# A change to a kernel

A Trainium2 kernel in Tile for eight cores. Each change is traced through the code before it is run; then its result is given, and at the end why.

## The inputs

From the reference program:

~~~python
kernel_name = 'mk_conv_preact_d2_conv_nchw16_9132c0'
~~~

The reference program's inputs, by name, type and shape, before any split over the cores:

~~~text
x: bfloat16 [4, 16, 256, 256]
L0_conv_conv_w: bfloat16 [400, 16, 3, 3]
L0_conv_conv_b: bfloat16 [400]
L1_conv_base_weight: bfloat16 [16, 16, 9, 9]
L1_conv_spline_weight: bfloat16 [16, 16, 9, 9, 8]
L1_conv_spline_scaler: bfloat16 [16, 16, 9, 9]
L1_conv_bias_weight: bfloat16 [16]
~~~

## The kernel

This version passes the check below.

~~~python
import ml_dtypes
import numpy as np
import concourse.bass as bass
from concourse import libnrt, mybir
from concourse.kernels.custom_comms.mesh import tile_mesh_allgather_device
BF = mybir.dt.bfloat16
F16 = mybir.dt.float16
F32 = mybir.dt.float32
ALU = mybir.AluOpType
ACT = mybir.ActivationFunctionType
AX = mybir.AxisListType
RING = [0, 1, 2, 3, 5, 6, 7, 8]
U_GROUPS = [
    [(6, 1, 3), (11, 2, 2), (16, 1, 3)],
    [(0, 1, 5), (5, 5, 3)],
    [(20, 1, 5), (9, 5, 3)],
]
PITCH = 260
WROWS = 136
G8 = [list(range(8))]
SCALE = 1.0 / 256.0
PL = 66 * 256
TW = 488
def input_shard_spec():
    return {"x": (("core_a", "core_b"), None, None, None)}
def _tables():
    p = np.arange(128)
    sel = np.zeros((128, 2, 32), np.float32)
    for r in range(2):
        sel[p, r, 16 * r + p % 16] = SCALE
    ca = p // 8
    cj = p % 16
    a1 = (ca[:, None] // 2 == ca[None, :] // 2) / 16.0
    a1j = (ca[:, None] // 2 == cj[None, :] // 2) / 16.0
    a2 = (cj[:, None] // 2 == cj[None, :] // 2) / 16.0
    mats = np.concatenate([a1, a1j, a2], axis=1).astype(np.float32)
    ul = [u0 + us * k for grp in U_GROUPS for (u0, us, n) in grp for k in range(n)]
    perm = np.zeros((100, 4, 24, 16), np.float32)
    for pp in range(100):
        for i in range(4):
            c, u = 4 * i + pp // 25, pp % 25
            for k, uu in enumerate(ul):
                perm[pp, i, k, c] = float(u == uu) - float(u == 12)
    tab = np.zeros((8, 128, TW), np.float32)
    hf = p // 64
    f = (p // 16) % 4
    dd = np.array([0, 2, 1, 3])[f]
    z = 1.5 - f
    a = np.abs(np.abs(z) - 2)
    g0 = np.maximum(2 - a, 0) ** 3 - 4 * np.maximum(1 - a, 0) ** 3
    gm0 = g0 * (z >= 0)
    for core in range(8):
        h = core & 1
        t = tab[core]
        for k in range(8):
            t[:, k] = 0.5 if k // 2 == core // 2 else 0.0
        m0 = np.where(hf == 0, float(h == 1), 1.0)
        m1 = np.where(hf == 1, float(h == 0), 1.0)
        t[:, 8], t[:, 9] = m0, m1
        t[:, 10], t[:, 11] = g0 * (1 - m0), g0 * (1 - m1)
        t[:, 12], t[:, 13] = gm0 * (1 - m0), gm0 * (1 - m1)
        t[:, 14] = np.where((hf == 0) & (dd == 0) & (h == 0), 0.0, 1.0)
        t[:, 15] = np.where((hf == 1) & (dd == 3) & (h == 1), 0.0, 1.0)
        t[:, 16] = np.where((p // 16) % 2 == 0, float(h == 1), float(h == 0))
        t[:, 17] = 1.5 - f
        t[:, 18] = (f - 1.5) / 2.5
        t[:, 19], t[:, 20] = g0, gm0
        for s in range(4):
            t[:, 25 + s] = dd == s
    tab[:, :, 40:104] = sel.reshape(128, 64)
    tab[:, :, 104:488] = mats
    return perm.reshape(100, 4 * 384).astype(ml_dtypes.bfloat16), tab
def kernel(tc, ins, outs):
    nc = tc.nc
    x, out = ins["x"], outs[0]
    cw, cb = ins["L0_conv_conv_w"], ins["L0_conv_conv_b"]
    bw, sw = ins["L1_conv_base_weight"], ins["L1_conv_spline_weight"]
    sc, bias = ins["L1_conv_spline_scaler"], ins["L1_conv_bias_weight"]
    perm_np, tab_np = _tables()
    perm_d = nc.inline_tensor(perm_np, name="perm_tab")
    tab_d = nc.inline_tensor(tab_np, name="core_tab")
    xwh = nc.dram_tensor("x_halo", [16, 2, 5 * PITCH], BF)
    xjd = nc.dram_tensor("x_rows", [2, 16, 64, 256], BF)
    xw = nc.dram_tensor("xw_pad", [16, WROWS, PITCH], BF)
    x1d = nc.dram_tensor("x1_rows", [2, 16, 66, 256], BF)
    wspl_d = nc.dram_tensor("w_spline", [2, 4, 16, 144], F16)
    wbase_d = nc.dram_tensor("w_base", [16, 144], F16)
    gath = nc.dram_tensor("gath_rows", [4, 16, 256, 256], BF)
    pid = nc.sync.partition_id()
    h128 = (pid % 2) * 128
    pida = nc.scalar.partition_id()
    h128a = (pida % 2) * 128
    ctx = tc.sbuf_pool(name="const", bufs=1)
    const = ctx.__enter__()
    tab = const.tile([128, TW], F32, name="tab")
    mats = tab[:, 104:488]
    sel = const.tile([128, 2, 32], BF, name="sel")
    bias_p = const.tile([128, 1], F32, name="bias_p")
    bias_b = const.tile([128, 1], BF, name="bias_b")
    w1 = const.tile([128, 384], BF, name="w1")
    w2 = const.tile([128, 128], BF, name="w2")
    xj = const.tile([128, 8, 2, 256], BF, name="xj")
    xc = const.tile([128, 8, 2, 256], BF, name="xc")
    xh = const.tile([32, 256], BF, name="xh")
    xch = const.tile([32, 256], BF, name="xch")
    x1 = const.tile([128, 8, 2, 256], BF, name="x1")
    x1h = const.tile([32, 256], BF, name="x1h")
    st2 = const.tile([128, 8, 6], F32, name="st2")
    wt = const.tile([128, 2, 4, 3, 32], F16, name="wt")
    ws = const.tile([128, 3, 32], F16, name="ws")
    eps1 = const.tile([128, 1], F32, name="eps1")
    warm = const.tile([128, 1], F32, name="warm")
    nc.vector.memset(eps1[:], 1e-5)
    nc.scalar.activation(warm[:], eps1[:], ACT.Sqrt)
    with tc.sbuf_pool(name="init", bufs=1) as ini, tc.psum_pool(name="psi", bufs=1) as psi:
        xa = ini.tile([128, 16, 512], BF, name="xa")
        xs = x[0].rearrange("c (s r) w -> (c s) (r w)", s=8)
        for k in range(4):
            nc.sync.dma_start(xa[:, 4 * k:4 * k + 4, :].rearrange("p a b -> p (a b)"), xs[:, 2048 * k:2048 * (k + 1)])
        xo = ini.tile([128, 16, 256], BF, name="xo")
        own = x[0, :, bass.ds(h128, 128), :]
        nc.sync.dma_start(xo[:], own.rearrange("c (s r) w -> c s r w", s=8))
        hl = ini.tile([32, 5, 256], BF, name="hl")
        nc.sync.dma_start(hl[:].rearrange("p r w -> p (r w)"), bass.AP(x, 125 * 256, [[256, 2], [65536, 16], [1, 1280]]))
        nc.scalar.dma_start(tab[:], tab_d[bass.ds(pida, 1), :, :].rearrange("a p k -> (a p) k"))
        wn = ini.tile([100, 4, 144], BF, name="wn")
        wr = ini.tile([100, 4, 145], BF, name="wr")
        bn = ini.tile([100, 4, 1], BF, name="bn")
        perm = ini.tile([100, 4, 384], BF, name="perm")
        nc.scalar.dma_start(wn[:], bass.AP(cw, 0, [[144, 100], [14400, 4], [1, 144]]))
        nc.scalar.dma_start(perm[:].rearrange("p i m -> p (i m)"), perm_d[:, :])
        nc.gpsimd.dma_start(bn[:], bass.AP(cb, 0, [[1, 100], [100, 4], [1, 1]]))
        for r in range(2):
            src = x[0, :, bass.ds(h128a, 128), :]
            src = bass.AP(src.tensor, src.offset + r * 256, [[65536, 16], [512, 64], [1, 256]])
            nc.scalar.dma_start(xjd[r, :, :, :], src)
        nc.gpsimd.tensor_copy(sel[:].rearrange("p a b -> p (a b)"), tab[:, 40:104])
        wv = wn[:].rearrange("p i (c k) -> p i k c", k=9)
        rv = wr[:, :, 0:144].rearrange("p i (k c) -> p i k c", k=9)
        for a_, b_, n in ((0, 0, 4), (4, 5, 4), (8, 4, 1)):
            for i in range(4):
                nc.gpsimd.tensor_copy(rv[:, i, a_:a_ + n, :], wv[:, i, b_:b_ + n, :])
        nc.gpsimd.tensor_copy(wr[:, :, 144:145], bn[:])
        pw1 = psi.tile([128, 384], F32, name="pw1")
        pw2 = psi.tile([128, 128], F32, name="pw2")
        nc.gpsimd.memset(w2[:], 0.0)
        for i in range(4):
            nc.tensor.matmul(pw1[:], lhsT=wr[:, i, 0:128], rhs=perm[:, i, :], start=(i == 0), stop=(i == 3))
        for t in range(3):
            for i in range(4):
                nc.tensor.matmul(pw2[32 * t:32 * t + 17, :], lhsT=wr[:, i, 128:145], rhs=perm[:, i, 128 * t:128 * t + 128], start=(i == 0), stop=(i == 3))
        nc.scalar.copy(w1[:], pw1[:])
        for t in range(3):
            nc.scalar.copy(w2[32 * t:32 * t + 17, :], pw2[32 * t:32 * t + 17, :])
        st = ini.tile([128, 16, 6], F32, name="st")
        for k in range(16):
            nc.vector.bn_stats(st[:, k, :], xa[:, k, :])
        mv = ini.tile([128, 2], F32, name="mv")
        nc.vector.bn_aggr(mv[:], st[:].rearrange("p a b -> p (a b)"))
        me = ini.tile([128, 2], F32, name="me")
        nc.vector.tensor_copy(me[:, 0:1], mv[:, 0:1])
        nc.vector.scalar_tensor_tensor(me[:, 1:2], mv[:, 0:1], mv[:, 0:1], mv[:, 1:2], ALU.mult, ALU.add)
        pm = psi.tile([128, 2, 2], F32, name="pm")
        nc.tensor.matmul(pm[:, 0, :], lhsT=mats[:, 0:128], rhs=me[:], start=True, stop=True)
        nc.tensor.matmul(pm[:, 1, :], lhsT=mats[:, 128:256], rhs=me[:], start=True, stop=True)
        gs = ini.tile([128, 2, 2], F32, name="gs")
        nc.vector.tensor_copy(gs[:], pm[:])
        va = ini.tile([128, 2], F32, name="va")
        nc.vector.tensor_mul(va[:], gs[:, :, 0], gs[:, :, 0])
        nc.vector.tensor_sub(va[:], gs[:, :, 1], va[:])
        sd = ini.tile([128, 2], F32, name="sd")
        nc.scalar.activation(sd[:], va[:], ACT.Sqrt, bias=eps1[:])
        rs = ini.tile([128, 2], F32, name="rs")
        nc.vector.reciprocal(rs[:], sd[:])
        nb = ini.tile([128, 2], F32, name="nb")
        nc.vector.scalar_tensor_tensor(nb[:], gs[:, :, 0], -1.0, rs[:], ALU.mult, ALU.mult)
        xn = ini.tile([128, 16, PITCH], BF, name="xn")
        nc.gpsimd.memset(xn[:, :, 0:2], 0.0)
        nc.gpsimd.memset(xn[:, :, 258:260], 0.0)
        hn = ini.tile([32, 5, PITCH], BF, name="hn")
        nc.gpsimd.memset(hn[:], 0.0)
        hm = ini.tile([32, 4, PITCH], BF, name="hm")
        nc.gpsimd.memset(hm[:], 0.0)
        nc.vector.tensor_scalar(xn[:, :, 2:258], xo[:], rs[:, 0:1], nb[:, 0:1], ALU.mult, ALU.add)
        nc.sync.dma_start(xw[:, 4:132, :].rearrange("c (s r) w -> c s (r w)", s=8), xn[:].rearrange("p r w -> p (r w)"))
        hs = ini.tile([32, 2], F32, name="hs")
        nc.vector.tensor_mul(hs[:, 0:1], rs[0:32, 1:2], tab[0:32, 16:17])
        nc.vector.tensor_mul(hs[:, 1:2], nb[0:32, 1:2], tab[0:32, 16:17])
        nc.vector.tensor_scalar(hm[:, :, 2:258], hl[:, 1:5, :], hs[:, 0:1], hs[:, 1:2], ALU.mult, ALU.add)
        for s_ in range(2):
            nc.sync.dma_start(
                bass.AP(xw, (2 if s_ == 0 else 132) * PITCH, [[WROWS * PITCH, 16], [1, (2 + s_) * PITCH]]),
                hm[16 * s_:16 * s_ + 16, s_:2 * s_ + 2, :].rearrange("p r w -> p (r w)"))
        nc.gpsimd.tensor_scalar(hn[:, :, 2:258], hl[:], rs[0:32, 1:2], nb[0:32, 1:2], ALU.mult, ALU.add)
        nc.gpsimd.dma_start(xwh[:, :, :].rearrange("c s m -> s c m"), hn[:].rearrange("p r w -> p (r w)"))
        nc.gpsimd.tensor_copy(xh[:], hl[:, 2, :])
        for j in range(4):
            nc.gpsimd.dma_start(xj[32 * j:32 * j + 32, :, :, :].rearrange("p g q w -> p g (q w)"), bass.AP(xjd, j * 512, [[16384, 32], [2048, 8], [1, 512]]))
        cs = ini.tile([128, 2], F32, name="cs")
        nc.vector.tensor_scalar(cs[:, 0:1], rs[:, 1:2], SCALE, None, ALU.mult)
        nc.vector.tensor_scalar(cs[:, 1:2], nb[:, 1:2], SCALE, None, ALU.mult)
        nc.gpsimd.tensor_scalar(xch[:], xh[:], cs[0:32, 0:1], cs[0:32, 1:2], ALU.mult, ALU.add)
        for g in range(8):
            nc.gpsimd.tensor_scalar(xc[:, g].rearrange("p b c -> p (b c)"), xj[:, g].rearrange("p b c -> p (b c)"), cs[:, 0:1], cs[:, 1:2], ALU.mult, ALU.add)
        swt = ini.tile([128, 2, 9, 72], BF, name="swt")
        sct = ini.tile([128, 2, 9, 9], BF, name="sct")
        bwt = ini.tile([128, 2, 9, 9], BF, name="bwt")
        for oo in range(2):
            nc.gpsimd.dma_start(swt[:, oo].rearrange("p k n -> p (k n)"), bass.AP(sw, oo * 10368, [[648, 16], [20736, 8], [1, 648]]))
            nc.gpsimd.dma_start(sct[:, oo].rearrange("p k n -> p (k n)"), bass.AP(sc, oo * 1296, [[81, 16], [2592, 8], [1, 81]]))
            nc.gpsimd.dma_start(bwt[:, oo].rearrange("p k n -> p (k n)"), bass.AP(bw, oo * 1296, [[81, 16], [2592, 8], [1, 81]]))
        nc.gpsimd.dma_start(bias_b[:], bass.AP(bias, 0, [[0, 8], [1, 16], [1, 1]]))
        nc.gpsimd.tensor_copy(bias_p[:], bias_b[:])
        prod = ini.tile([128, 18, 9, 8], F32, name="prod")
        nc.gpsimd.tensor_tensor(
            prod[:],
            swt[:].rearrange("p o k (n s) -> p (o k) n s", s=8),
            sct[:].rearrange("p o k n -> p (o k) n").unsqueeze(3).to_broadcast([128, 18, 9, 8]),
            ALU.mult,
        )
        acc = ini.tile([128, 2, 72], F32, name="acc")
        bac = ini.tile([128, 2, 9], F32, name="bac")
        pv = prod[:].rearrange("p (o k) n s -> p o k (n s)", o=2)
        nc.gpsimd.tensor_add(acc[:], pv[:, :, 0, :], pv[:, :, 1, :])
        nc.gpsimd.tensor_add(bac[:], bwt[:, :, 0, :], bwt[:, :, 1, :])
        for k in range(2, 9):
            nc.gpsimd.tensor_add(acc[:], acc[:], pv[:, :, k, :])
            nc.gpsimd.tensor_add(bac[:], bac[:], bwt[:, :, k, :])
        av = acc[:].rearrange("p o (n s) -> p (o n) s", s=8)
        dif = ini.tile([128, 18, 4], F32, name="dif")
        nc.gpsimd.tensor_sub(dif[:], av[:, :, 4:8], av[:, :, 0:4])
        lh = ini.tile([128, 2, 4, 18], F16, name="lh")
        nc.gpsimd.tensor_scalar(lh[:, 0].rearrange("p f m -> p m f"), av[:, :, 0:4], 1.0 / 6.0, None, ALU.mult)
        nc.gpsimd.tensor_scalar(lh[:, 1].rearrange("p f m -> p m f"), dif[:], 1.0 / 6.0, None, ALU.mult)
        bh = ini.tile([128, 18], F16, name="bh")
        nc.gpsimd.tensor_copy(bh[:], bac[:].rearrange("p o n -> p (o n)"))
        nc.gpsimd.dma_start(bass.AP(wspl_d, 0, [[18, 128], [2304, 8], [1, 18]]), lh[:].rearrange("p a f m -> p (a f) m"))
        nc.gpsimd.dma_start(bass.AP(wbase_d, 0, [[18, 128], [1, 18]]), bh[:])
        wv_ = ini.tile([128, 2, 16, 9], F16, name="wv_")
        wb_ = ini.tile([128, 16, 9], F16, name="wb_")
        for hf in range(2):
            nc.gpsimd.dma_start(wv_[64 * hf:64 * hf + 64].rearrange("p a o n -> p a (o n)"), bass.AP(wspl_d, 0, [[144, 64], [9216, 2], [1, 144]]))
        nc.gpsimd.dma_start(wb_[:].rearrange("p o n -> p (o n)"), bass.AP(wbase_d, 0, [[0, 8], [144, 16], [1, 144]]))
        nc.gpsimd.memset(wt[:], 0.0)
        wsf = ini.tile([128, 3, 2, 16], F32, name="wsf")
        mk2 = ini.tile([128, 3, 16], F32, name="mk2")
        for r in range(2):
            for fi in range(2):
                for dy in range(3):
                    nc.gpsimd.tensor_copy(wt[:, fi, r + dy, :, 16 * r:16 * r + 16], wv_[:, fi, :, 3 * dy:3 * dy + 3].rearrange("p o x -> p x o"))
            for dy in range(3):
                d = r + dy
                dst = mk2[:] if dy else wsf[:, :, r, :]
                nc.gpsimd.tensor_scalar(dst, wb_[:, :, 3 * dy:3 * dy + 3].rearrange("p o n -> p n o"), tab[:, 25 + d:26 + d], None, ALU.mult)
                if dy:
                    nc.gpsimd.tensor_add(wsf[:, :, r, :], wsf[:, :, r, :], mk2[:])
        nc.gpsimd.tensor_copy(ws[:].rearrange("p a b -> p (a b)"), wsf[:].rearrange("p a r b -> p (a r b)"))
    tctx = tc.sbuf_pool(name="t23", bufs=1, reuse_waits="tile")
    tp = tctx.__enter__()
    ynx = [[tp.tile([128, 512], F32, name=f"{nm}{i}") for nm in ("y", "nx")] for i in range(2)]
    fcount = [0]
    t2 = tp.tile([128, 2, 33, 256], BF, name="t2")
    t3 = tp.tile([128, 32, 256], BF, name="t3")
    def load_t2(hf, par, k0, n):
        q = 64 * hf
        o = (32 * hf + k0) * 256 + (16 * PL if par == 0 else 256)
        nc.sync.dma_start(t2[q:q + 64, par, k0:k0 + n, :].rearrange("p r w -> p (r w)"), bass.AP(x1d, o, [[0, 4], [PL, 16], [1, n * 256]]))
    def load_t3(hf, p0, n):
        for i in range(2):
            q = 64 * hf + 32 * i
            o = (32 * hf + p0) * 256 + (256 if i else 16 * PL)
            nc.sync.dma_start(t3[q:q + 32, p0:p0 + n, :].rearrange("p r w -> p (r w)"), bass.AP(x1d, o, [[256, 2], [PL, 16], [1, n * 256]]))
    with (
        tc.sbuf_pool(name="s1", bufs=2, reuse_waits="tile") as s1,
        tc.sbuf_pool(name="s1c", bufs=1, reuse_waits="tile") as s1c,
        tc.sbuf_pool(name="s1e", bufs=7, reuse_waits="tile") as s1e,
        tc.psum_pool(name="pl", bufs=2, reuse_waits="tile") as pl,
        tc.psum_pool(name="pr", bufs=1, reuse_waits="tile") as pr,
    ):
        xcts = []
        for i in range(2):
            t_ = s1c.tile([128, 16, PITCH], BF, name=f"xct{i}")
            nc.gpsimd.memset(t_[:], 1.0)
            xcts.append(t_)
        plane = WROWS * PITCH
        def offsets(t):
            res = []
            for (u0, us, n) in U_GROUPS[t]:
                dy, dx = u0 // 5 - 2, u0 % 5 - 2
                step = 1 if us == 1 else (2 if us == 2 else PITCH)
                res.append((dy, dx, step, n))
            return res
        def k1_(lg, rp, first):
            for t in range(3):
                nc.tensor.matmul(lg[:, t, :], lhsT=w1[:, 128 * t:128 * t + 128], rhs=rp, start=first, stop=not first)
        def k2_(lg, rx, first):
            for t in range(3):
                nc.tensor.matmul(lg[:, t, :], lhsT=w2[32 * t:32 * t + 17, :], rhs=rx[32 * t:32 * t + 17], start=first, stop=not first)
        def post(lg, px):
            e = s1e.tile([128, 3, 512], BF, name="e")
            ex = s1e.tile([128, 3, 512], BF, name="ex")
            nc.scalar.activation(e[:], lg[:], ACT.Exp)
            nc.vector.tensor_mul(
                ex[:].rearrange("p t (r w) -> p t r w", w=256),
                e[:].rearrange("p t (r w) -> p t r w", w=256),
                px,
            )
            return e, ex
        def finish(num, den, np_, n, xcv, xv, dst):
            y, nx = ynx[fcount[0] % 2]
            fcount[0] += 1
            nc.vector.tensor_scalar(y[:np_, :n], den, SCALE, None, ALU.add)
            nc.vector.tensor_add(nx[:np_, :n], num, xcv)
            nc.vector.reciprocal(y[:np_, :n], y[:np_, :n])
            nc.gpsimd.tensor_mul(nx[:np_, :n], nx[:np_, :n], y[:np_, :n])
            nc.gpsimd.tensor_add(dst, nx[:np_, :n], xv)
        def load_xt(xt, src, o, pl_, run):
            for t in range(3):
                nc.sync.dma_start(
                    xt[32 * t:32 * t + 16, :, :].rearrange("p r w -> p (r w)")[:, 0:run],
                    bass.AP(src, o, [[pl_, 16], [1, run]]))
        def load_group(gi):
            pt = s1.tile([128, 3, 16, PITCH], BF, name="pt")
            xt = xcts[gi % 2]
            row0 = 16 * gi + 4
            load_xt(xt, xw, row0 * PITCH + 2, plane, 16 * PITCH)
            for t in range(3):
                k0 = 0
                for (dy, dx, step, n) in offsets(t):
                    o = (row0 + dy) * PITCH + dx + 2
                    nc.sync.dma_start(
                        pt[16 * k0:16 * (k0 + n), t, :, :].rearrange("p r w -> p (r w)"),
                        bass.AP(xw, o, [[step, n], [plane, 16], [1, 16 * PITCH]]),
                    )
                    k0 += n
            return pt, xt
        def load_halo():
            pt = s1.tile([128, 3, 16, PITCH], BF, name="pt")
            pv = pt[:].rearrange("p t r w -> p t (r w)")
            for t in range(3):
                k0 = 0
                for (dy, dx, step, n) in offsets(t):
                    nc.sync.dma_start(
                        pv[16 * k0:16 * (k0 + n), t, 0:1556],
                        bass.AP(xwh, (2 + dy) * PITCH + dx + 2, [[step, n], [10 * PITCH, 16], [1, 1556]]))
                    k0 += n
            load_xt(xcts[1], xwh, 2 * PITCH + 2, 10 * PITCH, 1556)
            return pt
        groups = {}
        with tc.manual_schedule(engines={mybir.EngineType.PE}):
            pt = load_halo()
            hv = lambda v: v.rearrange("p (s w) -> p s w", s=2)[:, :, 0:256]
            lg = pl.tile([128, 3, 512], F32, name="lg")
            k1_(lg, hv(pt[:, 0].rearrange("p r w -> p (r w)")[:, 0:2600]), True)
            k2_(lg, hv(xcts[1][:].rearrange("p r w -> p (r w)")[:, 0:2600]), False)
            he, hex_ = post(lg, pt[:].rearrange("p t r w -> p t (r w)")[:, :, 0:2600].rearrange("p t (s w) -> p t s w", s=2)[:, :, :, 0:256])
            def halo_sel():
                num = pr.tile([128, 512], F32, name="num")
                den = pr.tile([128, 512], F32, name="den")
                for ps, src in ((den, he), (num, hex_)):
                    for r in range(2):
                        for t in range(3):
                            nc.tensor.matmul(ps[0:32, 0:256], lhsT=sel[:, r, :], rhs=src[:, t, 256 * r:256 * r + 256], start=(r == 0 and t == 0), stop=(r == 1 and t == 2))
                finish(num[0:32, 0:256], den[0:32, 0:256], 32, 256, xch[:], xh[:], x1h[:])
                nc.gpsimd.dma_start(bass.AP(x1d, 16 * PL, [[PL, 16], [1, 256]]), x1h[0:16, :])
                nc.gpsimd.dma_start(bass.AP(x1d, 65 * 256, [[PL, 16], [1, 256]]), x1h[16:32, :])
            es = {}
            acc_ps = {}
            def sel_units(S, half):
                gi, r = S // 2, S % 2
                if r == 0 and half == 0:
                    acc_ps[gi] = (pr.tile([128, 512], F32, name="den"), pr.tile([128, 512], F32, name="num"))
                ps = acc_ps[gi][half]
                for t in range(3):
                    for j in range(4):
                        nc.tensor.matmul(ps[32 * j:32 * j + 32, :], lhsT=sel[:, r, :], rhs=es[4 * S + j][half][:, t, :], start=(r == 0 and t == 0), stop=(r == 1 and t == 2))
                if r == 1 and half == 1:
                    den, num = acc_ps.pop(gi)
                    fl = lambda v: v[:, gi, :, :].rearrange("p m w -> p (m w)")
                    finish(num[:], den[:], 128, 512, fl(xc), fl(xj), fl(x1))
                    nc.vector.bn_stats(st2[:, gi, :], fl(x1))
                    nc.gpsimd.dma_start(
                        bass.AP(x1d, (8 * gi + 1) * 256, [[512, 4], [PL, 32], [1, 512]]),
                        x1[:, gi, :, :].rearrange("p m w -> p (m w)"))
            for n in range(0, 64, 2):
                S, j = n // 4, n % 4
                gi, r = S // 2, S % 2
                if r == 0 and j == 0:
                    groups[gi] = load_group(gi)
                pt, xt = groups[gi]
                ra = slice(4 * j + r, 4 * j + 4, 2)
                rb = slice(4 * j + 4 + r, 4 * j + 8, 2)
                lga = pl.tile([128, 3, 512], F32, name="lg")
                k1_(lga, pt[:, 0, ra, 0:256], True)
                k2_(lga, xt[:, ra, 0:256], False)
                es[n] = post(lga, pt[:, :, ra, 0:256])
                lgb = pl.tile([128, 3, 512], F32, name="lg")
                k2_(lgb, xt[:, rb, 0:256], True)
                k1_(lgb, pt[:, 0, rb, 0:256], False)
                es[n + 1] = post(lgb, pt[:, :, rb, 0:256])
                if n == 0:
                    halo_sel()
                if S:
                    sel_units(S - 1, j // 2)
            sel_units(15, 0)
            sel_units(15, 1)
    with (
        tc.sbuf_pool(name="s2", bufs=1, reuse_waits="tile") as s2,
        tc.sbuf_pool(name="s2w", bufs=2, reuse_waits="tile") as s2w,
        tc.psum_pool(name="p2", bufs=2) as p2,
        tc.psum_pool(name="p2s", bufs=1) as p2s,
    ):
        load_t2(0, 0, 0, 9)
        load_t2(0, 1, 0, 9)
        load_t2(1, 0, 0, 9)
        load_t2(1, 1, 0, 9)
        for k_ in range(3):
            for hf in range(2):
                load_t3(hf, 8 * k_, 8)
            for hf in range(2):
                load_t2(hf, 0, 8 * k_ + 9, 8)
                load_t2(hf, 1, 8 * k_ + 9, 8)
        for hf in range(2):
            load_t3(hf, 24, 8)
        mv = s2.tile([128, 2], F32, name="mv2")
        nc.vector.bn_aggr(mv[:], st2[:].rearrange("p a b -> p (a b)"))
        me = s2.tile([128, 2], F32, name="me2")
        nc.vector.tensor_copy(me[:, 0:1], mv[:, 0:1])
        nc.vector.scalar_tensor_tensor(me[:, 1:2], mv[:, 0:1], mv[:, 0:1], mv[:, 1:2], ALU.mult, ALU.add)
        ev = s2.tile([128, 8, 2], F32, name="ev")
        tile_mesh_allgather_device(tc, ev[:], me[:], "R p f -> S p R f", replica_groups=G8)
        em = s2.tile([128, 2, 8], F32, name="em")
        nc.vector.tensor_mul(em[:], ev[:].rearrange("p r k -> p k r"), tab[:, 0:8].unsqueeze(1).to_broadcast([128, 2, 8]))
        ms = s2.tile([128, 2], F32, name="ms")
        nc.vector.tensor_reduce(ms[:], em[:], axis=AX.X, op=ALU.add)
        pm = p2s.tile([128, 2], F32, name="pm2")
        nc.tensor.matmul(pm[:], lhsT=mats[:, 256:384], rhs=ms[:], start=True, stop=True)
        gs = s2.tile([128, 2], F32, name="gs2")
        nc.vector.tensor_copy(gs[:], pm[:])
        va = s2.tile([128, 1], F32, name="va2")
        nc.vector.tensor_mul(va[:], gs[:, 0:1], gs[:, 0:1])
        nc.vector.tensor_sub(va[:], gs[:, 1:2], va[:])
        sd = s2.tile([128, 1], F32, name="sd2")
        nc.scalar.activation(sd[:], va[:], ACT.Sqrt, bias=eps1[:])
        rs = s2.tile([128, 1], F32, name="rs2")
        nc.vector.reciprocal(rs[:], sd[:])
        nb = s2.tile([128, 1], F32, name="nb2")
        nc.vector.scalar_tensor_tensor(nb[:], gs[:, 0:1], -1.0, rs[:], ALU.mult, ALU.mult)
        zs = s2.tile([128, 1], F32, name="zs")
        nc.vector.tensor_scalar(zs[:], rs[:], 2.5, None, ALU.mult)
        zb = s2.tile([128, 1], F32, name="zb")
        nc.vector.tensor_scalar(zb[:], nb[:], 2.5, tab[:, 17:18], ALU.mult, ALU.add)
        th = s2.tile([128, 1], F32, name="th")
        nc.vector.tensor_mul(th[:], sd[:], tab[:, 18:19])
        nc.vector.tensor_add(th[:], th[:], gs[:, 0:1])
        NG = 2 + 66 * 258
        gt = s2.tile([128, NG], F16, name="gt")
        gm = s2.tile([128, NG], F16, name="gm")
        sl = s2.tile([128, 2 + 32 * 258], F16, name="sl")
        gv = gt[:, 2:].rearrange("p (a r w) -> p a r w", a=2, w=258)
        mv_ = gm[:, 2:].rearrange("p (a r w) -> p a r w", a=2, w=258)
        sv = sl[:, 2:].rearrange("p (r w) -> p r w", w=258)
        zero = s2.tile([128, 132], F16, name="zero")
        nc.gpsimd.memset(zero[:], 0.0)
        z66 = zero[:].rearrange("p (r k) -> p r k", k=2)
        nc.gpsimd.tensor_scalar(gt[:, 0:2], zero[:, 0:2], tab[:, 19:20], None, ALU.add)
        nc.gpsimd.tensor_scalar(gt[:, 2:].rearrange("p (r w) -> p r w", w=258)[:, :, 256:258], z66, tab[:, 19:20], None, ALU.add)
        nc.gpsimd.tensor_scalar(gm[:, 0:2], zero[:, 0:2], tab[:, 20:21], None, ALU.add)
        nc.gpsimd.tensor_scalar(gm[:, 2:].rearrange("p (r w) -> p r w", w=258)[:, :, 256:258], z66, tab[:, 20:21], None, ALU.add)
        nc.gpsimd.memset(sl[:, 0:2], 0.0)
        nc.gpsimd.memset(sv[:, :, 256:258], 0.0)
        for k in range(4):
            nc.scalar.activation(sv[:, 8 * k:8 * k + 8, 0:256], t3[:, 8 * k:8 * k + 8, :], ACT.Silu, bias=nb[:], scale=rs[:])
        nc.vector.tensor_scalar(sv[:, 0, 0:256], sv[:, 0, 0:256], tab[:, 14:15], None, ALU.mult)
        nc.vector.tensor_scalar(sv[:, 31, 0:256], sv[:, 31, 0:256], tab[:, 15:16], None, ALU.mult)
        def feat(k0, kn):
            tin = t2[:, :, k0:k0 + kn, :]
            go, mo = gv[:, :, k0:k0 + kn, 0:256], mv_[:, :, k0:k0 + kn, 0:256]
            ts = [s2w.tile([128, 2, 4, 256], F16, name=nm) for nm in ("fa", "fw", "fw2", "fy2")]
            a, w, w2q, y2 = [t_[:, :, :kn, :] for t_ in ts]
            nc.scalar.activation(a, tin, ACT.Abs, bias=zb[:], scale=zs[:])
            nc.vector.tensor_scalar(mo, tin, th[:], None, ALU.is_ge)
            nc.vector.tensor_scalar(a, a, 2.0, None, ALU.subtract)
            ai = a.bitcast(mybir.dt.int16)
            nc.vector.tensor_scalar(ai, ai, 0x7FFF, None, ALU.bitwise_and)
            nc.vector.tensor_scalar(w, a, 2.0, 2.0, ALU.min, ALU.subtract)
            nc.vector.tensor_scalar(a, a, 1.0, 1.0, ALU.min, ALU.subtract)
            nc.scalar.activation(w2q, w, ACT.Square)
            nc.scalar.activation(y2, a, ACT.Square, scale=2.0)
            nc.vector.tensor_mul(w2q, w2q, w)
            nc.vector.tensor_mul(y2, y2, a)
            nc.vector.tensor_sub(go, y2, w2q)
            nc.gpsimd.tensor_mul(mo, mo, go)
        def fix(par, row, mc, c0, c1):
            nc.vector.tensor_scalar(gv[:, par, row, 0:256], gv[:, par, row, 0:256], tab[:, mc:mc + 1], tab[:, c0:c0 + 1], ALU.mult, ALU.add)
            nc.vector.tensor_scalar(mv_[:, par, row, 0:256], mv_[:, par, row, 0:256], tab[:, mc:mc + 1], tab[:, c1:c1 + 1], ALU.mult, ALU.add)
        feat_rows = [
            [(0, 3), (3, 3), (6, 3)],
            [(9, 4), (13, 4)],
            [(17, 4), (21, 4)],
            [(25, 4), (29, 4)],
        ]
        def feats(st):
            for k0, kn in feat_rows[st]:
                feat(k0, kn)
            if st == 0:
                fix(0, 0, 8, 10, 12)
            if st == 3:
                fix(1, 32, 9, 11, 13)
        def route(arm):
            me = arm.logical % 8
            src = int(arm) % 128
            dst = libnrt.logical_to_physical_core_id(arm.logical - me, arm.node_id_4)
            pa = libnrt.PhysicalAddress.from_phys(dst, node_id=arm.node_id_4)
            mask = libnrt.get_dma_mask_from_physical(src, dst)
            total = 0
            for r_ in range(8):
                s_ = libnrt.logical_to_physical_core_id(arm.logical - me + r_, arm.node_id_4)
                total += bin(libnrt.get_dma_mask_from_physical(s_, dst)).count("1")
            return me, pa, mask, total
        feats(0)
        with tc.collective(replica_groups=G8, shared_outs=[gath[:, :, :, :]], sems=4) as cc:
            for st in range(4):
                if st < 3:
                    feats(st + 1)
                pss = [p2.tile([128, 512], F32, name=f"ps{hf}") for hf in range(2)]
                passes = []
                for fi, src in ((0, gt), (1, gm)):
                    for d in range(4):
                        for dx in range(3):
                            passes.append((src, wt[:, fi, d, dx, :], d, dx))
                passes += [(sl, ws[:, dx, :], None, dx) for dx in range(3)]
                for pi, (src, wv, d, dx) in enumerate(passes):
                    for j in range(4):
                        for hf in range(2):
                            p0 = 64 * hf
                            if d is None:
                                o = 2 + (8 * st + 2 * j) * 258 + dx - 1
                            else:
                                o = 2 + ((d % 2) * 33 + 8 * st + 2 * j + d // 2) * 258 + dx - 1
                            b0 = src[p0:p0 + 64, o:o + 256]
                            rhs = bass.AP(b0.tensor, b0.offset, [list(b0.ap[0]), [258, 2], [1, 256]])
                            nc.tensor.matmul(pss[hf][32 * j:32 * j + 32, :], lhsT=wv[p0:p0 + 64, :], rhs=rhs, start=(pi == 0), stop=(pi == len(passes) - 1))
                os_ = []
                for hf in range(2):
                    o_ = s2w.tile([128, 512], BF, name=f"o_{hf}")
                    nc.vector.scalar_tensor_tensor(
                        o_[:], pss[hf][:], bias_p[:],
                        x1[:, 4 * hf + st, :, :].rearrange("p a b -> p (a b)"), ALU.add, ALU.add)
                    os_.append(o_)
                for arm in tc.SwitchCoreId([mybir.EngineType.Pool], n=256):
                    me, pa, mask, total = route(arm)
                    b, h = me // 2, me % 2
                    for hf in range(2):
                        row = 128 * h + 64 * hf + 16 * st
                        cc.remote_dma(
                            bass.AP(gath, b * 1048576 + row * 256, [[1024, 4], [256, 2], [65536, 16], [512, 2], [1, 256]]),
                            os_[hf][:], remote_sem=cc.sems[st], pid=pa.pnc, routing_id=pa.rid, dma_engine_mask=mask)
                    if me == 0:
                        cc.wait_inc(cc.sems[st], 2 * total, acquire=[bass.AP(gath, 16 * st * 256, [[65536, 64], [16384, 4], [1, 4096]])])
                nc.sync.dma_start(
                    bass.AP(out, 16 * st * 256, [[65536, 64], [16384, 4], [1, 4096]]),
                    bass.AP(gath, 16 * st * 256, [[65536, 64], [16384, 4], [1, 4096]]),
                    cond=(pid == 0))
    tctx.__exit__(None, None, None)
    ctx.__exit__(None, None, None)
~~~

## The check

Each version is built for the chip and then run in the instruction-level simulator with its race detector on. The run must end, and the outputs must be finite and agree with the reference within bounds. A version can fail by a data race, a semaphore race, a deadlock, NaN or inf, wrong values, a read of memory that it has not written, or a refusal by the build. The simulator fills memory that was never written with NaN and refuses most reads of bytes that still belong to an earlier tile. Tile gives a tile its slot at its first write; tiles of one tag take their slots in the order in which the code first writes them, while other ready work may be reordered; a deadlock over slots is found when the kernel is built.

## Change 1, to the kernel above

~~~diff
--- before.py
+++ after.py
@@ -18,8 +18,12 @@
 PITCH = 260
 WROWS = 136
 G8 = [list(range(8))]
-SCALE = 1.0 / 256.0
+SEL = 1.0 / 256.0
+SHIFT = 60.0
+SCALE = float(np.exp(-SHIFT)) * SEL
+LIMIT = 140.0
 PL = 66 * 256
+PLANE = WROWS * PITCH
 TW = 488
 def input_shard_spec():
     return {"x": (("core_a", "core_b"), None, None, None)}
@@ -27,7 +31,7 @@
     p = np.arange(128)
     sel = np.zeros((128, 2, 32), np.float32)
     for r in range(2):
-        sel[p, r, 16 * r + p % 16] = SCALE
+        sel[p, r, 16 * r + p % 16] = SEL
     ca = p // 8
     cj = p % 16
     a1 = (ca[:, None] // 2 == ca[None, :] // 2) / 16.0
@@ -69,14 +73,26 @@
             t[:, 25 + s] = dd == s
     tab[:, :, 40:104] = sel.reshape(128, 64)
     tab[:, :, 104:488] = mats
-    return perm.reshape(100, 4 * 384).astype(ml_dtypes.bfloat16), tab
+    q = np.arange(128)
+    guard = np.zeros((128, 532), np.float32)
+    guard[:, 0:128] = p[:, None] // 8 == q[None, :] % 16
+    guard[:, 128:256] = p[:, None] // 8 == q[None, :] % 32
+    guard[:32, 256:384] = p[:32, None] % 16 == q[None, :] % 16
+    guard[:32, 384:512] = p[:32, None] % 16 == q[None, :] % 32
+    guard[:, 512:520] = p[:, None] % 8 == np.arange(8)[None, :]
+    guard[:32, 520:522] = p[:32, None] // 16 == np.arange(2)[None, :]
+    guard[:, 522] = p % 32 == 16
+    guard[:, 523] = 1.0
+    guard = guard.astype(ml_dtypes.bfloat16)
+    return guard, perm.reshape(100, 4 * 384).astype(ml_dtypes.bfloat16), tab
 def kernel(tc, ins, outs):
     nc = tc.nc
     x, out = ins["x"], outs[0]
     cw, cb = ins["L0_conv_conv_w"], ins["L0_conv_conv_b"]
     bw, sw = ins["L1_conv_base_weight"], ins["L1_conv_spline_weight"]
     sc, bias = ins["L1_conv_spline_scaler"], ins["L1_conv_bias_weight"]
-    perm_np, tab_np = _tables()
+    guard_np, perm_np, tab_np = _tables()
+    guard_d = nc.inline_tensor(guard_np, name="guard_tab")
     perm_d = nc.inline_tensor(perm_np, name="perm_tab")
     tab_d = nc.inline_tensor(tab_np, name="core_tab")
     xwh = nc.dram_tensor("x_halo", [16, 2, 5 * PITCH], BF)
@@ -109,6 +125,10 @@
     wt = const.tile([128, 2, 4, 3, 32], F16, name="wt")
     ws = const.tile([128, 3, 32], F16, name="ws")
     eps1 = const.tile([128, 1], F32, name="eps1")
+    okf = const.tile([128, 1], F32, name="okf")
+    kneg = const.tile([128, 1], F32, name="kneg")
+    cnt_i = const.tile([1, 1], mybir.dt.int32, name="cnt_i")
+    nc.vector.memset(kneg[:], -SHIFT)
     warm = const.tile([128, 1], F32, name="warm")
     nc.vector.memset(eps1[:], 1e-5)
     nc.scalar.activation(warm[:], eps1[:], ACT.Sqrt)
@@ -152,6 +172,11 @@
         nc.scalar.copy(w1[:], pw1[:])
         for t in range(3):
             nc.scalar.copy(w2[32 * t:32 * t + 17, :], pw2[32 * t:32 * t + 17, :])
+        aw1 = ini.tile([128, 384], F32, name="aw1")
+        aw2 = ini.tile([128, 128], F32, name="aw2")
+        nc.scalar.activation(aw1[:], pw1[:], ACT.Abs)
+        for t in range(3):
+            nc.scalar.activation(aw2[32 * t:32 * t + 17, :], pw2[32 * t:32 * t + 17, :], ACT.Abs)
         st = ini.tile([128, 16, 6], F32, name="st")
         for k in range(16):
             nc.vector.bn_stats(st[:, k, :], xa[:, k, :])
@@ -196,6 +221,43 @@
         nc.gpsimd.tensor_copy(xh[:], hl[:, 2, :])
         for j in range(4):
             nc.gpsimd.dma_start(xj[32 * j:32 * j + 32, :, :, :].rearrange("p g q w -> p g (q w)"), bass.AP(xjd, j * 512, [[16384, 32], [2048, 8], [1, 512]]))
+        guard = ini.tile([128, 532], BF, name="guard")
+        nc.gpsimd.dma_start(guard[:], guard_d[:, :])
+        ab = xa[:].rearrange("p a b -> p (a b)")
+        I16 = mybir.dt.int16
+        mxs = ini.tile([128, 2], F32, name="mxs")
+        nc.vector.tensor_scalar(ab[:, 0:4160].bitcast(I16), xn[:].rearrange("p r w -> p (r w)").bitcast(I16), 0x7FFF, None, ALU.bitwise_and)
+        wd_ = 4160
+        while wd_ > 65:
+            wd_ //= 2
+            nc.vector.tensor_max(ab[:, 0:wd_], ab[:, 0:wd_], ab[:, wd_:2 * wd_])
+        nc.vector.tensor_reduce(mxs[:, 0:1], ab[:, 0:65], axis=AX.X, op=ALU.max)
+        ah = ab[0:32, 4160:5460]
+        nc.vector.tensor_scalar(ah.bitcast(I16), hn[:].rearrange("p r w -> p (r w)").bitcast(I16), 0x7FFF, None, ALU.bitwise_and)
+        nc.vector.tensor_max(ah[:, 0:650], ah[:, 0:650], ah[:, 650:1300])
+        nc.vector.tensor_max(ah[:, 0:325], ah[:, 0:325], ah[:, 325:650])
+        nc.vector.tensor_reduce(mxs[0:32, 1:2], ah[:, 0:325], axis=AX.X, op=ALU.max)
+        r8 = ini.tile([128, 10], BF, name="r8")
+        nc.vector.tensor_scalar(r8[:, 0:8], guard[:, 512:520], mxs[:, 0:1], None, ALU.mult)
+        nc.vector.tensor_scalar(r8[0:32, 8:10], guard[0:32, 520:522], mxs[0:32, 1:2], None, ALU.mult)
+        pv_ = psi.tile([128, 2, 10], F32, name="pv_")
+        for i in range(2):
+            nc.tensor.matmul(pv_[:, i, 0:8], lhsT=guard[:, 128 * i:128 * i + 128], rhs=r8[:, 0:8], start=True, stop=True)
+            nc.tensor.matmul(pv_[:, i, 8:10], lhsT=guard[0:32, 256 + 128 * i:384 + 128 * i], rhs=r8[0:32, 8:10], start=True, stop=True)
+        vb = ini.tile([128, 2], F32, name="vb")
+        nc.vector.tensor_reduce(vb[:], pv_[:], axis=AX.X, op=ALU.max)
+        nc.vector.tensor_add(vb[:, 1:2], vb[:, 1:2], guard[:, 522:523])
+        bd = psi.tile([128, 4], F32, name="bd")
+        for t in range(3):
+            nc.tensor.matmul(bd[:, t:t + 1], lhsT=aw1[:, 128 * t:128 * t + 128], rhs=vb[:, 0:1], start=True, stop=False)
+            nc.tensor.matmul(bd[:, t:t + 1], lhsT=aw2[32 * t:32 * t + 17, :], rhs=vb[32 * t:32 * t + 17, 1:2], start=False, stop=True)
+        bm = ini.tile([128, 1], F32, name="bm")
+        nc.vector.tensor_reduce(bm[:], bd[:, 0:3], axis=AX.X, op=ALU.max)
+        nc.vector.tensor_scalar(okf[:], bm[:], LIMIT, None, ALU.is_le)
+        one1 = ini.tile([128, 1], F32, name="one1")
+        nc.vector.memset(one1[:], 1.0)
+        nc.tensor.matmul(bd[0:1, 3:4], lhsT=okf[:], rhs=one1[:], start=True, stop=True)
+        nc.vector.tensor_copy(cnt_i[:], bd[0:1, 3:4])
         cs = ini.tile([128, 2], F32, name="cs")
         nc.vector.tensor_scalar(cs[:, 0:1], rs[:, 1:2], SCALE, None, ALU.mult)
         nc.vector.tensor_scalar(cs[:, 1:2], nb[:, 1:2], SCALE, None, ALU.mult)
@@ -282,7 +344,6 @@
             t_ = s1c.tile([128, 16, PITCH], BF, name=f"xct{i}")
             nc.gpsimd.memset(t_[:], 1.0)
             xcts.append(t_)
-        plane = WROWS * PITCH
         def offsets(t):
             res = []
             for (u0, us, n) in U_GROUPS[t]:
@@ -299,7 +360,7 @@
         def post(lg, px):
             e = s1e.tile([128, 3, 512], BF, name="e")
             ex = s1e.tile([128, 3, 512], BF, name="ex")
-            nc.scalar.activation(e[:], lg[:], ACT.Exp)
+            nc.scalar.activation(e[:], lg[:], ACT.Exp, bias=kneg[:], scale=okf[:])
             nc.vector.tensor_mul(
                 ex[:].rearrange("p t (r w) -> p t r w", w=256),
                 e[:].rearrange("p t (r w) -> p t r w", w=256),
@@ -319,23 +380,26 @@
                 nc.sync.dma_start(
                     xt[32 * t:32 * t + 16, :, :].rearrange("p r w -> p (r w)")[:, 0:run],
                     bass.AP(src, o, [[pl_, 16], [1, run]]))
-        def load_group(gi):
-            pt = s1.tile([128, 3, 16, PITCH], BF, name="pt")
-            xt = xcts[gi % 2]
+        def load_group(gi, pt=None, xt=None):
+            if pt is None:
+                pt = s1.tile([128, 3, 16, PITCH], BF, name="pt")
+                xt = xcts[gi % 2]
             row0 = 16 * gi + 4
-            load_xt(xt, xw, row0 * PITCH + 2, plane, 16 * PITCH)
+            load_xt(xt, xw, row0 * PITCH + 2, PLANE, 16 * PITCH)
             for t in range(3):
                 k0 = 0
                 for (dy, dx, step, n) in offsets(t):
                     o = (row0 + dy) * PITCH + dx + 2
                     nc.sync.dma_start(
                         pt[16 * k0:16 * (k0 + n), t, :, :].rearrange("p r w -> p (r w)"),
-                        bass.AP(xw, o, [[step, n], [plane, 16], [1, 16 * PITCH]]),
+                        bass.AP(xw, o, [[step, n], [PLANE, 16], [1, 16 * PITCH]]),
                     )
                     k0 += n
             return pt, xt
-        def load_halo():
-            pt = s1.tile([128, 3, 16, PITCH], BF, name="pt")
+        def load_halo(pt=None, xt=None):
+            if pt is None:
+                pt = s1.tile([128, 3, 16, PITCH], BF, name="pt")
+                xt = xcts[1]
             pv = pt[:].rearrange("p t r w -> p t (r w)")
             for t in range(3):
                 k0 = 0
@@ -344,16 +408,19 @@
                         pv[16 * k0:16 * (k0 + n), t, 0:1556],
                         bass.AP(xwh, (2 + dy) * PITCH + dx + 2, [[step, n], [10 * PITCH, 16], [1, 1556]]))
                     k0 += n
-            load_xt(xcts[1], xwh, 2 * PITCH + 2, 10 * PITCH, 1556)
+            load_xt(xt, xwh, 2 * PITCH + 2, 10 * PITCH, 1556)
             return pt
+        def hv(v):
+            return v.rearrange("p r w -> p (r w)")[:, 0:2600].rearrange("p (s w) -> p s w", s=2)[:, :, 0:256]
+        def hv3(v):
+            return v.rearrange("p t r w -> p t (r w)")[:, :, 0:2600].rearrange("p t (s w) -> p t s w", s=2)[:, :, :, 0:256]
         groups = {}
         with tc.manual_schedule(engines={mybir.EngineType.PE}):
             pt = load_halo()
-            hv = lambda v: v.rearrange("p (s w) -> p s w", s=2)[:, :, 0:256]
             lg = pl.tile([128, 3, 512], F32, name="lg")
-            k1_(lg, hv(pt[:, 0].rearrange("p r w -> p (r w)")[:, 0:2600]), True)
-            k2_(lg, hv(xcts[1][:].rearrange("p r w -> p (r w)")[:, 0:2600]), False)
-            he, hex_ = post(lg, pt[:].rearrange("p t r w -> p t (r w)")[:, :, 0:2600].rearrange("p t (s w) -> p t s w", s=2)[:, :, :, 0:256])
+            k1_(lg, hv(pt[:, 0]), True)
+            k2_(lg, hv(xcts[1][:]), False)
+            he, hex_ = post(lg, hv3(pt[:]))
             def halo_sel():
                 num = pr.tile([128, 512], F32, name="num")
                 den = pr.tile([128, 512], F32, name="den")
@@ -404,6 +471,79 @@
                     sel_units(S - 1, j // 2)
             sel_units(15, 0)
             sel_units(15, 1)
+    okv = nc.values_load(cnt_i[0:1, 0:1], min_val=0, max_val=128)
+    with tc.If(okv < 128):
+        with (
+            tc.sbuf_pool(name="sl", bufs=1) as sp,
+            tc.psum_pool(name="slp", bufs=1) as spp,
+        ):
+            mxd = nc.dram_tensor("slow_max", [128, 512], F32)
+            mmd = nc.dram_tensor("slow_max16", [16, 512], F32)
+            spt = sp.tile([128, 3, 16, PITCH], BF, name="spt")
+            sxt = sp.tile([128, 16, PITCH], BF, name="sxt")
+            nc.vector.memset(sxt[:], 1.0)
+            def slow_block(rp, rx, px, raw_ap, stores):
+                lg = spp.tile([128, 3, 512], F32, name="slg")
+                k1_(lg, rp, True)
+                k2_(lg, rx, False)
+                ls = sp.tile([128, 3, 512], F32, name="ls")
+                nc.vector.tensor_copy(ls[:], lg[:])
+                mx = sp.tile([128, 512], F32, name="smx")
+                nc.vector.tensor_max(mx[:], ls[:, 0, :], ls[:, 1, :])
+                nc.vector.tensor_max(mx[:], mx[:], ls[:, 2, :])
+                nc.sync.dma_start(mxd[:, :], mx[:])
+                m8 = sp.tile([16, 8, 512], F32, name="m8")
+                nc.sync.dma_start(m8[:], bass.AP(mxd, 0, [[512, 16], [8192, 8], [1, 512]]))
+                mm = sp.tile([16, 512], F32, name="mm")
+                nc.vector.tensor_scalar(mm[:], m8[:, 0, :], 0.0, None, ALU.max)
+                for k in range(1, 8):
+                    nc.vector.tensor_max(mm[:], mm[:], m8[:, k, :])
+                nc.sync.dma_start(mmd[:, :], mm[:])
+                nc.sync.dma_start(mx[:], bass.AP(mmd, 0, [[0, 8], [512, 16], [1, 512]]))
+                for t in range(3):
+                    nc.vector.tensor_sub(ls[:, t, :], ls[:, t, :], mx[:])
+                e = sp.tile([128, 3, 512], BF, name="se")
+                ex = sp.tile([128, 3, 512], BF, name="sex")
+                nc.scalar.activation(e[:], ls[:], ACT.Exp)
+                ec = sp.tile([16, 512], F32, name="sec")
+                nc.scalar.activation(ec[:], mm[:], ACT.Exp, scale=-1.0)
+                nc.vector.tensor_scalar(ec[:], ec[:], SEL, None, ALU.mult)
+                nc.vector.tensor_mul(
+                    ex[:].rearrange("p t (r w) -> p t r w", w=256), e[:].rearrange("p t (r w) -> p t r w", w=256), px)
+                den = spp.tile([32, 512], F32, name="sden")
+                num = spp.tile([32, 512], F32, name="snum")
+                for ps, src in ((den, e), (num, ex)):
+                    for t in range(3):
+                        nc.tensor.matmul(ps[:], lhsT=sel[:, 0, :], rhs=src[:, t, :], start=(t == 0), stop=(t == 2))
+                y = sp.tile([16, 512], F32, name="sy")
+                nx = sp.tile([16, 512], F32, name="snx")
+                raw = sp.tile([16, 2, 256], BF, name="sraw")
+                xb = sp.tile([16, 2, 256], BF, name="sxb")
+                nc.sync.dma_start(raw[:], raw_ap)
+                nc.vector.tensor_add(y[:], den[0:16, :], ec[:])
+                nc.vector.reciprocal(y[:], y[:])
+                nc.vector.tensor_mul(nx[:].rearrange("p (r w) -> p r w", w=256), ec[:].rearrange("p (r w) -> p r w", w=256), rx[0:16])
+                nc.vector.tensor_add(nx[:], nx[:], num[0:16, :])
+                nc.vector.tensor_mul(nx[:], nx[:], y[:])
+                nc.vector.tensor_add(xb[:].rearrange("p r w -> p (r w)"), nx[:], raw[:].rearrange("p r w -> p (r w)"))
+                stores(xb)
+            load_halo(spt, sxt)
+            def store_halo(xb):
+                nc.sync.dma_start(bass.AP(x1d, 16 * PL, [[PL, 16], [1, 256]]), xb[:, 0, :])
+                nc.sync.dma_start(bass.AP(x1d, 65 * 256, [[PL, 16], [1, 256]]), xb[:, 1, :])
+            slow_block(hv(spt[:, 0]), hv(sxt[:]), hv3(spt[:]), bass.AP(x, 127 * 256, [[65536, 16], [256, 2], [1, 256]]), store_halo)
+            for gi in range(8):
+                load_group(gi, spt, sxt)
+                for j in range(4):
+                    for r in range(2):
+                        rows = slice(4 * j + r, 4 * j + 4, 2)
+                        pr_ = 8 * gi + 2 * j
+                        def store(xb, r=r, pr_=pr_):
+                            nc.sync.dma_start(bass.AP(x1d, r * 16 * PL + (pr_ + 1) * 256, [[PL, 16], [1, 512]]), xb[:].rearrange("p r w -> p (r w)"))
+                        slow_block(spt[:, 0, rows, 0:256], sxt[:, rows, 0:256], spt[:, :, rows, 0:256],
+                                   bass.AP(xjd, r * 262144 + pr_ * 256, [[16384, 16], [256, 2], [1, 256]]), store)
+                nc.sync.dma_start(x1[:, gi, :, :].rearrange("p m w -> p (m w)"), bass.AP(x1d, (8 * gi + 1) * 256, [[512, 4], [PL, 32], [1, 512]]))
+                nc.vector.bn_stats(st2[:, gi, :], x1[:, gi, :, :].rearrange("p m w -> p (m w)"))
     with (
         tc.sbuf_pool(name="s2", bufs=1, reuse_waits="tile") as s2,
         tc.sbuf_pool(name="s2w", bufs=2, reuse_waits="tile") as s2w,
~~~

### Trace

1. The diff, in order.
 - Constants: `SEL` = 1/256, `SHIFT` = 60, `SCALE` = e^-60/256, `LIMIT` = 140, `PLANE`. `sel` is filled with `SEL`.
 - `_tables` returns an extra `guard` [128, 532] in bf16.
 - `const` gains `okf`, `kneg` and `cnt_i`.
 - `init` gains `aw1`, `aw2`, `guard`, `mxs`, `r8`, `vb`, `bm`, `one1`. `psi` gains `pv_` and `bd`. `xa` is reused as scratch for absolute maxima.
 - `post` takes `bias=kneg`, `scale=okf`.
 - `load_group` and `load_halo` accept caller tiles; `hv` and `hv3` become functions.
 - After s1, `values_load` and `tc.If(okv < 128)` hold a slow path with pools `sl` and `slp` and DRAM buffers `mxd` and `mmd`.

2. Does the shift preserve the softmax? The table subtracts tap 12, so the centre logit is 0. The fast path forms sum(e^(l-60))/256 + e^-60/256, and the numerator uses `xc` = xn * SCALE. Both sides carry e^-60, and the ratio is unchanged. `SCALE` is about 8.76e-27/256 = 3.4e-29, normal in fp32 and bf16. Its reciprocal is 2.9e28. At the limit, e^(140-60) = 5.5e34 fits bf16, and times x and summed with factor 1/256 stays below 3e38. Logits under about -27 underflow, but weigh less than 2e-12 of the centre. `SCALE` is no longer a power of two, yet `xc` is rounded once to bf16 either way. Values hold.

3. Who writes `kneg` and `okf` before ACT reads them? `nc.vector.memset(kneg[:], -SHIFT)` at the start, and `nc.vector.tensor_scalar(okf[:], bm[:], LIMIT, ...)` in init. Tile tracks both. Pointer scalars [128,1] on an activation are legal, since ACT takes scale and bias so.

4. The scratch in `xa`: `bn_stats` reads it first on the same tile, so the overwrite is a tracked WAR. Width 4160 = 16*260 matches `xn`, whose pads are memset and whose centre is written. The halving runs 4160, 2080, 1040, 520, 260, 130, 65 and stops, with the last step leaving 65 columns. Each `tensor_max` has output equal to in0 and in1 disjoint. `ah` is columns 4160:5460 = 1300 = 5*260, inside 8192; 650, 325, then a reduce. `hn` is written by gpsimd before, and tracked.

5. Unwritten reads in the guard? `mxs[:,0]` is full, `mxs[0:32,1]` is read only at 0:32. `r8[:,0:8]` is full and `r8[0:32,8:10]` is used with K=32. `guard[0:32, 256+128i:384+128i]` gives 256:384 and 384:512, both in range. `pv_` columns 0:8 and 8:10 cover all ten for both i, so the reduce reads written data. `aw2` is written and read only on rows 32t..32t+16. Those rows of `vb` exist.

6. Indexing: `xn` has partition 8c+s, and p//8 == q%16 picks channel q%16, as the patch tile 16k+c needs. For `vb[:,1]`, q%32 < 16 is the channel and q%32 == 16 gets 1 for the bias row. The bound is therefore sound.

7. PSUM flags in `bd`: can a later start spoil an earlier group? Column t opens and closes before t+1 opens, and `start` clears bits, not data. Row tiles: the K=17 matmuls at rows 0, 32, 64 all write the `bd` bank. The Trainium skill warns that different row tiles must not write one bank together. Between any two of them lies a K=128 matmul of the next t, which uses every row group, and matmuls complete in program order. The last, `bd[0:1, 3:4]`, is K=128 as well. This closes. Banks in `psi`: pw1, pw2, pm, pv_, bd = 5 of 8.

8. The count: `okf` against `one1` sums to 128.0 when all pass, copied by VectorE to int32 in `cnt_i`. GpSimd touches no PSUM here.

9. Space. In s1: const 31360, t23 58368, s1 49920, s1c 16640, s1e 43008, together 199296, under about 208 KiB. In s2 it is tighter. With 32-byte padding, gt and gm 34080 each, sl 16544, zero 288, small tiles 480: 85472. s2w: 2*(4*4096+2*1024) = 36864. Sum 31360 + 58368 + 85472 + 36864 = 212064. The growth from the change is 96 bytes, and about 212,800 are usable, leaving about 750. It fits on these printed tiles; scratch inside the allgather is not shown.

10. The If block's space: spt 24960, sxt 8320, ls 6144, smx 2048, m8 16384, mm 2048, se and sex 6144, the rest about 8 KiB, about 74 KB beside 90 KB. PSUM: slg 3 banks, sden and snum one each: 5.

11. Is the block sound if entered? `k2_` reads `sxt` rows 32t..32t+16, memset then loaded. Halo runs 0:1556 and `hv` reads 0:256 and 1300:1556. `mxd` is stored and reread, and `mmd` likewise, through Tile-tracked DRAM as `wspl_d` is. Stores: r*16*PL + (pr_+1)*256, last pr_ = 62 writing rows 63 and 64 of 66. `raw` at r*262144 matches 16*64*256. Each VectorE op has at most one PSUM input: `den[0:16]` with `ec`, `num[0:16]` with `nx`. Then `x1` and `st2` are rewritten before `bn_aggr`. Slots with bufs=1 are rewritten only after the previous block's last reader, in code order.

12. Will the branch be taken? The weight values are not printed. Either way the results follow the reference: the slow path uses a true maximum clipped at 0 and a centre term `ec` = e^-mm/256.

13. After the If, `load_t2` reads `x1d`, whose writers are the fast gpsimd DMAs or the slow sync DMAs. Tile carries dependencies across the block, which it schedules as one unit. Peers may take different branches, but the allgather only waits for them.

14. Weighing: no step reached a fault. The riskiest new access is the runtime read of `cnt_i` with the branch over `x1d`, `x1` and `st2`, closed by `nc.vector.tensor_copy(cnt_i[:], bd[0:1, 3:4])` and Tile's tracking of those tensors. The residual doubts are the roughly 750 spare bytes in s2 and the handling of the If by the builder. The forecast is a pass.

Verdict before the run: it passes the check (chance of passing: 75 in 100).

### Result

The version failed with a data race.

~~~text
concourse.bass_interp.WorkerRaceCondition: Worker process crashed during simulation: 1 (exit code 1), 2 (exit code 1), 3 (exit code 1), 4 (exit code 1), 5 (exit code 1), 6 (exit code 1), 7 (exit code 1), 8 (exit code 1)
Worker 1 raised bass_rust.PsumBankConflict: PSUM bank conflict (core 0): PE WRITE(bd_276) and the earlier PE WRITE(bd_276) both use PSUM bank 4, partitions 0-31, and nothing orders them: the earlier instruction is PE instruction #44 and engine PE is only synchronized with PE instructions through #42. PSUM collision: two Tensor Engine matmuls from different row tiles (stationary operands at SBUF partitions 0 and 32, tiling mode 32x128) write the same PSUM bank quadrant (partitions 0-127 and 0-127) without ordering. The PE array runs different row tiles of one tiling mode concurrently; on trn2 t [cut]
Prior Instruction I-278 :  PE Matmult wait:S[DVE_88]>=49 out=[dt.float32@bd_276_set:[[4, 128], [1, 1]]] in=[dt.float32@vb_273_set+1:[[2, 17], [1, 1]], dt.float32@aw2_187_set:[[128, 17], [1, 128]]] start_tensor_calc=False stop_tensor_calc=True tile_size=(32, 128) tile_position=(0, 0)  layer=timed_kernel
Current Instruction I-280 :  PE Matmult out=[dt.float32@bd_276_set+1:[[4, 128], [1, 1]]] in=[dt.float32@vb_273_set+65:[[2, 17], [1, 1]], dt.float32@aw2_187_set+4096:[[128, 17], [1, 128]]] start_tensor_calc=False stop_tensor_calc=True tile_size=(32, 128) tile_position=(32, 0)  layer=timed_kernel
Prior Instruction Traceback:
File "kernel.py", line 253, in kernel
nc.tensor.matmul(bd[:, t:t + 1], lhsT=aw2[32 * t:32 * t + 17, :], rhs=vb[32 * t:32 * t + 17, 1:2], start=False, stop=True)
Current Instruction Traceback:
File "kernel.py", line 253, in tile_ow
~~~

## Trying a fix

The message reports PE writes I-278 and I-280, both to tile `bd`, PSUM bank 4, from row tiles at SBUF partitions 0 and 32, mode 32x128. PE instruction #44 is the earlier one, and PE is synchronized only through #42. These are the `aw2[32 * t:32 * t + 17, :]` matmuls for t = 0 and t = 1, added by the change. Step 7 of the trace named this hazard but closed it with the K=128 matmul between them. For the detector that is only queue order, and Tile adds no more between two TensorE writes to one tile. The pair t = 1, 2 repeats the slip. A repair can keep the row tiles of the `aw2` matmuls out of one bank. Three one-bank tiles do so without extra waits, as `k2_` already does with `lg[:, t, :]`; the slow path uses `k2_` too. `pv_` has only row start 0.

~~~diff
--- before.py
+++ after.py
@@ -248,15 +248,17 @@
         nc.vector.tensor_reduce(vb[:], pv_[:], axis=AX.X, op=ALU.max)
         nc.vector.tensor_add(vb[:, 1:2], vb[:, 1:2], guard[:, 522:523])
-        bd = psi.tile([128, 4], F32, name="bd")
+        bd = [psi.tile([128, 2], F32, name=f"bd{t}") for t in range(3)]
+        bs = ini.tile([128, 3], F32, name="bs")
         for t in range(3):
-            nc.tensor.matmul(bd[:, t:t + 1], lhsT=aw1[:, 128 * t:128 * t + 128], rhs=vb[:, 0:1], start=True, stop=False)
-            nc.tensor.matmul(bd[:, t:t + 1], lhsT=aw2[32 * t:32 * t + 17, :], rhs=vb[32 * t:32 * t + 17, 1:2], start=False, stop=True)
+            nc.tensor.matmul(bd[t][:, 0:1], lhsT=aw1[:, 128 * t:128 * t + 128], rhs=vb[:, 0:1], start=True, stop=False)
+            nc.tensor.matmul(bd[t][:, 0:1], lhsT=aw2[32 * t:32 * t + 17, :], rhs=vb[32 * t:32 * t + 17, 1:2], start=False, stop=True)
+            nc.vector.tensor_copy(bs[:, t:t + 1], bd[t][:, 0:1])
         bm = ini.tile([128, 1], F32, name="bm")
-        nc.vector.tensor_reduce(bm[:], bd[:, 0:3], axis=AX.X, op=ALU.max)
+        nc.vector.tensor_reduce(bm[:], bs[:], axis=AX.X, op=ALU.max)
         nc.vector.tensor_scalar(okf[:], bm[:], LIMIT, None, ALU.is_le)
         one1 = ini.tile([128, 1], F32, name="one1")
         nc.vector.memset(one1[:], 1.0)
-        nc.tensor.matmul(bd[0:1, 3:4], lhsT=okf[:], rhs=one1[:], start=True, stop=True)
-        nc.vector.tensor_copy(cnt_i[:], bd[0:1, 3:4])
+        nc.tensor.matmul(bd[0][0:1, 1:2], lhsT=okf[:], rhs=one1[:], start=True, stop=True)
+        nc.vector.tensor_copy(cnt_i[:], bd[0][0:1, 1:2])
         cs = ini.tile([128, 2], F32, name="cs")
         nc.vector.tensor_scalar(cs[:, 0:1], rs[:, 1:2], SCALE, None, ALU.mult)
~~~

Each K=17 row tile now writes its own bank, so the reported pair and the pair for t = 1, 2 are gone. `psi` holds pw1, pw2, pm, pv_ and three bound tiles, 7 of 8 banks. `bs` adds 32 padded bytes to `init`, and all three columns are written before the reduce. The count uses a free column of the first tile. The main risk is a later fault, in the branch or the slow path, that the first one hid. Chance of passing: 77 in 100.

The patched version passed the check.

The run confirms that with one PSUM tile for each row tile the detector accepts the program and the outputs agree; it was not run on a chip. The patch cures the fault and adds no wait between the `aw2` matmuls. It gives up two more banks of `psi`, 7 of 8 instead of 5, and adds three VectorE copies into `bs`. The result does not say which branch the cores took, so the slow path is not proven. No other place to mend shows.

## Why change 1 failed

The rule that decides is in the Trainium skill's PSUM page: different row tiles may not access one bank at the same time, and software has to order them. Tile gives two TensorE accesses to one bank of one tile nothing beyond queue order. Before the change, `k2_` kept its row tiles apart, because each `lg[:, t, :]` fills a bank of its own.

Whether a chip would compute wrong sums here is not shown: the PSUM page measures silently wrong sums at 1-2 columns per matmul for different row tiles of one tiling mode, and here there is one column, but a K=128 matmul lies between the two. Whether the final output would change was not run.

The trace in hindsight. Step 7 cited the right warning, then closed it with "Between any two of them lies a K=128 matmul of the next t". The code does write the `aw1` matmul of t = 1 between the two, but neither it nor the queue order was an ordering between the two row tiles for the detector: "nothing orders them". The step's "This closes." was the false conclusion. The order in which the scheduler issued the matmuls is not printed.

"Column t opens and closes before t+1 opens" needs only the queue order that Tile keeps within one tile, so it holds. In the patched version each sum has its own bank, and the count matmul opens in `bd[0]` only after that sum was copied to `bs`.

To carry over. When a change adds matmuls from different row tiles of one tiling mode, such as stationary operands that start at partitions 0, 32 and 64, check that each row tile writes its own PSUM bank or quadrant, or that a real wait or an explicit drain orders their writes to a shared one. Do not count queue order, or a full-height matmul written between them in the source, as that wait.
